# Attention query path: PSUM bank assignment of the q/k/v/chans projections, query evacuation, and the logit products that read the query

A Trainium2 kernel in raw Bass, reviewed for correctness before it was run.

## The reference

~~~python
import numpy as np
import jax
import jax.numpy as jnp
def _softmax(x, axis=-1):
    return jax.nn.softmax(x, axis=axis)
def _gelu(x):
    return jax.nn.gelu(x, approximate=True)
def _silu(x):
    return jax.nn.silu(x)
def _sigmoid(x):
    return jax.nn.sigmoid(x)
def _layernorm(x, axis=-1, eps=1e-05):
    m = jnp.mean(x, axis=axis, keepdims=True)
    v = jnp.var(x, axis=axis, keepdims=True)
    return (x - m) / jnp.sqrt(v + eps)
def _scatter_add(tgt, idx, src, axis=0):
    return tgt.at[idx].add(src)
def _segment_sum(src, seg, n):
    return jax.ops.segment_sum(src, seg, n)
kernel_name = 'mk_conv_preact_d2_conv_nchw256_r4_45886f'
def setup_inputs(seed: int=0):
    np.random.seed(seed)
    _w = jnp.asarray
    def _rec_inputs():
        import jax
        import jax.numpy as jnp
        _gk = jax.random.key(seed)
        x = 7.22e-05 + 1 * jax.random.normal(jax.random.fold_in(_gk, 1), (8, 64, 16, 16), jnp.float32)
        return x
    x = _rec_inputs()
    def _L0_conv_setup():
        import jax, jax.numpy as jnp
        from jax import lax
        import numpy as np
        NUM_HEADS = 8
        KW = 3
        def _avgpool3(x):
            s = lax.reduce_window(x, 0.0, lax.add, (1, 1, KW, KW), (1, 1, 1, 1), ((0, 0), (0, 0), (1, 1), (1, 1)))
            return s / (KW * KW)
        def _unfold3(y):
            B, h, w, C = y.shape
            yp = jnp.pad(y, ((0, 0), (1, 1), (1, 1), (0, 0)))
            return jnp.stack([yp[:, i:i + h, j:j + w, :] for i in range(KW) for j in range(KW)], axis=3)
        key = jax.random.key(seed)
        ks = jax.random.split(key, 9)
        B, C, H, W = (8, 64, 16, 16)
        sd = 0.02
        return {'x': jax.random.normal(ks[0], (B, C, H, W), jnp.float32), 'W_qkv': jax.random.normal(ks[1], (4 * C, C), jnp.float32) * sd, 'b_qkv': jnp.zeros((4 * C,), jnp.float32), 'W1': jax.random.normal(ks[2], (C // 2, C), jnp.float32) * sd, 'b1': jnp.zeros((C // 2,), jnp.float32), 'W2': jax.random.normal(ks[3], (C, C // 2), jnp.float32) * sd, 'b2': jnp.zeros((C,), jnp.float32), 'Wp': jax.random.normal(ks[4], (C, C), jnp.float32) * sd, 'bp': jnp.zeros((C,), jnp.float32)}
    _L0_conv_all = _L0_conv_setup()
    _L0_conv_in = {k: v for k, v in _L0_conv_all.items() if k in ('W_qkv', 'b_qkv', 'W1', 'b1', 'W2', 'b2', 'Wp', 'bp')}
    del _L0_conv_all
    def _L1_conv_setup():
        import jax, jax.numpy as jnp
        import numpy as np
        DG, K, PAD = (4, 3, 1)
        K2 = K * K
        def _mdcn(x, offset, mask, weight):
            B, C, H, W = x.shape
            Cg = C // DG
            off = offset.reshape(B, DG, K2, 2, H, W)
            dy, dx = (off[:, :, :, 0], off[:, :, :, 1])
            m = mask.reshape(B, DG, K2, H, W)
            ki = jnp.repeat(jnp.arange(K), K)
            kj = jnp.tile(jnp.arange(K), K)
            hh = jnp.arange(H, dtype=x.dtype)
            ww = jnp.arange(W, dtype=x.dtype)
            py = hh[None, None, None, :, None] - PAD + ki[None, None, :, None, None] + dy
            px = ww[None, None, None, None, :] - PAD + kj[None, None, :, None, None] + dx
            y0 = jnp.floor(py)
            x0 = jnp.floor(px)
            wy = py - y0
            wx = px - x0
            y0i = y0.astype(jnp.int32)
            x0i = x0.astype(jnp.int32)
            xf = x.reshape(B, DG, Cg, H * W)
            def gather(yi, xi):
                valid = ((yi >= 0) & (yi < H) & (xi >= 0) & (xi < W)).astype(x.dtype)
                idx = jnp.clip(yi, 0, H - 1) * W + jnp.clip(xi, 0, W - 1)
                g = jnp.take_along_axis(xf, idx.reshape(B, DG, 1, K2 * H * W), axis=3)
                return g.reshape(B, DG, Cg, K2, H, W) * valid[:, :, None]
            v = gather(y0i, x0i) * ((1 - wy) * (1 - wx))[:, :, None] + gather(y0i, x0i + 1) * ((1 - wy) * wx)[:, :, None] + gather(y0i + 1, x0i) * (wy * (1 - wx))[:, :, None] + gather(y0i + 1, x0i + 1) * (wy * wx)[:, :, None]
            v = v * m[:, :, None]
            wr = weight.reshape(-1, DG, Cg, K2)
            return jnp.einsum('ogck,bgckhw->bohw', wr, v)
        key = jax.random.key(seed)
        k1, k2, k3, k4 = jax.random.split(key, 4)
        B, C, H, W, O = (2, 64, 50, 50, 64)
        x = jax.random.normal(k1, (B, C, H, W), jnp.float32)
        w_om = jax.random.normal(k2, (DG * 3 * K2, C, K, K), jnp.float32) * 0.01
        b_om = jax.random.normal(k3, (DG * 3 * K2,), jnp.float32) * 0.1
        w_dcn = jax.random.normal(k4, (O, C, K, K), jnp.float32) * (1.0 / np.sqrt(C * K2))
        return {'x': x, 'w_om': w_om, 'b_om': b_om, 'w_dcn': w_dcn}
    _L1_conv_all = _L1_conv_setup()
    _L1_conv_in = {k: v for k, v in _L1_conv_all.items() if k in ('w_om', 'b_om', 'w_dcn')}
    del _L1_conv_all
    return {'x': x, 'L0_conv_W_qkv': _L0_conv_in['W_qkv'], 'L0_conv_b_qkv': _L0_conv_in['b_qkv'], 'L0_conv_W1': _L0_conv_in['W1'], 'L0_conv_b1': _L0_conv_in['b1'], 'L0_conv_W2': _L0_conv_in['W2'], 'L0_conv_b2': _L0_conv_in['b2'], 'L0_conv_Wp': _L0_conv_in['Wp'], 'L0_conv_bp': _L0_conv_in['bp'], 'L1_conv_w_om': _L1_conv_in['w_om'], 'L1_conv_b_om': _L1_conv_in['b_om'], 'L1_conv_w_dcn': _L1_conv_in['w_dcn']}
def reference(x, L0_conv_W_qkv, L0_conv_b_qkv, L0_conv_W1, L0_conv_b1, L0_conv_W2, L0_conv_b2, L0_conv_Wp, L0_conv_bp, L1_conv_w_om, L1_conv_b_om, L1_conv_w_dcn):
    import jax
    import jax.numpy as jnp
    def _L0_conv_ref(x, W_qkv, b_qkv, W1, b1, W2, b2, Wp, bp):
        import jax, jax.numpy as jnp
        from jax import lax
        import numpy as np
        NUM_HEADS = 8
        KW = 3
        def _avgpool3(x):
            s = lax.reduce_window(x, 0.0, lax.add, (1, 1, KW, KW), (1, 1, 1, 1), ((0, 0), (0, 0), (1, 1), (1, 1)))
            return s / (KW * KW)
        def _unfold3(y):
            B, h, w, C = y.shape
            yp = jnp.pad(y, ((0, 0), (1, 1), (1, 1), (0, 0)))
            return jnp.stack([yp[:, i:i + h, j:j + w, :] for i in range(KW) for j in range(KW)], axis=3)
        B, C, H, W = x.shape
        nH = NUM_HEADS
        hd = C // nH
        scale = hd ** (-0.5)
        y = _avgpool3(x).transpose(0, 2, 3, 1)
        qkv = y @ W_qkv.T + b_qkv
        qkv = qkv.reshape(B, H, W, C, 4)
        q, k, v, chans = (qkv[..., 0], qkv[..., 1], qkv[..., 2], qkv[..., 3])
        g = jax.nn.sigmoid(jax.nn.relu(chans @ W1.T + b1) @ W2.T + b2)
        qh = q.reshape(B, H, W, nH, hd)
        kp = _unfold3(k).reshape(B, H, W, KW * KW, nH, hd)
        vp = _unfold3(v).reshape(B, H, W, KW * KW, nH, hd)
        attn = jnp.einsum('bhwnd,bhwknd->bhwnk', qh, kp) * scale
        attn = jax.nn.softmax(attn, axis=-1)
        out = jnp.einsum('bhwnk,bhwknd->bhwnd', attn, vp).reshape(B, H, W, C)
        out = out * g + out
        out = out @ Wp.T + bp
        return out.transpose(0, 3, 1, 2)
    def _L1_conv_ref(x, w_om, b_om, w_dcn):
        import jax, jax.numpy as jnp
        import numpy as np
        DG, K, PAD = (4, 3, 1)
        K2 = K * K
        def _mdcn(x, offset, mask, weight):
            B, C, H, W = x.shape
            Cg = C // DG
            off = offset.reshape(B, DG, K2, 2, H, W)
            dy, dx = (off[:, :, :, 0], off[:, :, :, 1])
            m = mask.reshape(B, DG, K2, H, W)
            ki = jnp.repeat(jnp.arange(K), K)
            kj = jnp.tile(jnp.arange(K), K)
            hh = jnp.arange(H, dtype=x.dtype)
            ww = jnp.arange(W, dtype=x.dtype)
            py = hh[None, None, None, :, None] - PAD + ki[None, None, :, None, None] + dy
            px = ww[None, None, None, None, :] - PAD + kj[None, None, :, None, None] + dx
            y0 = jnp.floor(py)
            x0 = jnp.floor(px)
            wy = py - y0
            wx = px - x0
            y0i = y0.astype(jnp.int32)
            x0i = x0.astype(jnp.int32)
            xf = x.reshape(B, DG, Cg, H * W)
            def gather(yi, xi):
                valid = ((yi >= 0) & (yi < H) & (xi >= 0) & (xi < W)).astype(x.dtype)
                idx = jnp.clip(yi, 0, H - 1) * W + jnp.clip(xi, 0, W - 1)
                g = jnp.take_along_axis(xf, idx.reshape(B, DG, 1, K2 * H * W), axis=3)
                return g.reshape(B, DG, Cg, K2, H, W) * valid[:, :, None]
            v = gather(y0i, x0i) * ((1 - wy) * (1 - wx))[:, :, None] + gather(y0i, x0i + 1) * ((1 - wy) * wx)[:, :, None] + gather(y0i + 1, x0i) * (wy * (1 - wx))[:, :, None] + gather(y0i + 1, x0i + 1) * (wy * wx)[:, :, None]
            v = v * m[:, :, None]
            wr = weight.reshape(-1, DG, Cg, K2)
            return jnp.einsum('ogck,bgckhw->bohw', wr, v)
        om = jax.lax.conv_general_dilated(x, w_om, (1, 1), ((PAD, PAD), (PAD, PAD)), dimension_numbers=('NCHW', 'OIHW', 'NCHW')) + b_om[None, :, None, None]
        o1, o2, mask = jnp.split(om, 3, axis=1)
        offset = jnp.concatenate([o1, o2], axis=1)
        mask = jax.nn.sigmoid(mask)
        return jax.nn.relu(_mdcn(x, offset, mask, w_dcn))
    def _gn(v, G=32, eps=1e-05):
        B_, C_, H_, W_ = v.shape
        g = v.reshape(B_, G, C_ // G, H_, W_)
        m = jnp.mean(g, axis=(2, 3, 4), keepdims=True)
        s = jnp.var(g, axis=(2, 3, 4), keepdims=True)
        return ((g - m) / jnp.sqrt(s + eps)).reshape(v.shape)
    def _ln_c(v, eps=1e-06):
        m = jnp.mean(v, axis=1, keepdims=True)
        s = jnp.var(v, axis=1, keepdims=True)
        return (v - m) / jnp.sqrt(s + eps)
    def _ln_t(v, eps=1e-05):
        m = jnp.mean(v, axis=-1, keepdims=True)
        s = jnp.var(v, axis=-1, keepdims=True)
        return (v - m) / jnp.sqrt(s + eps)
    def _to_tokens(v):
        B_, C_, H_, W_ = v.shape
        return v.reshape(B_, C_, H_ * W_).transpose(0, 2, 1)
    def _from_tokens(t, like):
        B_, C_, H_, W_ = like.shape
        return t.transpose(0, 2, 1).reshape(B_, C_, H_, W_)
    x = x + _L0_conv_ref(_gn(x), L0_conv_W_qkv, L0_conv_b_qkv, L0_conv_W1, L0_conv_b1, L0_conv_W2, L0_conv_b2, L0_conv_Wp, L0_conv_bp)
    x = x + _L1_conv_ref(_gn(x), L1_conv_w_om, L1_conv_b_om, L1_conv_w_dcn)
    return x
_drawn_inputs = setup_inputs
def setup_inputs(seed=0):
    import zlib
    import numpy as np
    out = dict(_drawn_inputs(seed))
    spreads = {'L0_conv_b_qkv': (0.0, 0.301),
     'L0_conv_b1': (0.0, 2.0),
     'L0_conv_b2': (0.0, 2.0),
     'L0_conv_bp': (0.0, 0.1)}
    factors = {'L0_conv_W_qkv': 6.861, 'L0_conv_W1': 64.0, 'L0_conv_W2': 64.0}
    for name, (base, spread) in spreads.items():
        noise = np.random.default_rng([zlib.crc32(name.encode()), seed]).standard_normal(out[name].shape)
        drawn = base * np.exp(spread * noise) if base else spread * noise
        out[name] = jnp.asarray(drawn.astype(out[name].dtype))
    for name, factor in factors.items():
        out[name] = (out[name] * factor).astype(out[name].dtype)
    return out
~~~

## The kernel before

This version passed the check below.

Parts that the change does not touch are left out, as marked.

~~~python
import concourse.bass as bass
from concourse import mybir
from contextlib import ExitStack
B, C, H, W = 8, 64, 16, 16
HW = H * W
HALVES = 2
J = B // HALVES
P = HALVES * C
N = J * HW
ALL = B * HW
TAPS = 9
PH, PW = H + 2, W + 2
HEADS, HD = 8, 8
SCALE = float(HD) ** -0.5
EPS = 1e-5
GC = 2
DG = 4
CG = C // DG
PAIRS = (TAPS + 1) // 2
OM = 3 * DG * TAPS
ND = DG * TAPS
STACK = 3 * ND
STRIP = 4
STRIPS = H // STRIP
WROWS = P // W
REACH = 2
SHIFTS = 5
FIRST_ROW = -(1 + REACH) - WROWS * (SHIFTS // 2)
SROWS = (STRIPS - 1) * STRIP + 2 + WROWS
TROWS = WROWS * (SHIFTS - 1) + SROWS
BANK = 512
OUTS = ALL // BANK
HF = HW // 2
CHUNKS = 3
TC = TAPS // CHUNKS
CONV = [0, 1, 2, 3]
TAPSTEPS = 6
CENTER = SHIFTS // 2
POOL_TAPS = 3
STEPS = 9
T = B * STEPS
RING = 12
HX = 6
LEAD = 4
BLOCKS = 5 * 3
WGROUPS = J * BLOCKS // 4
BY_POOL = (1, 3, 5, 7)
YW = [2 * HW, 2 * HW, HW]
MSLOT = 3 * BANK + 3 * HW
MASKS = {0: {4: 0, 8: 1}, 1: {0: 2, 2: 3, 4: 4, 8: 5}}
CHUNK, VALS = 6, 3
SEL_Y = {1: 0, 3: 1, 7: 2}
FINAL = 5
# ... lines 54 to 71 left out
def bass_local_attention_then_deformable_conv(nc, x, cf, wom, sel16, rows16, out):
    fp32, bf16, fp16 = mybir.dt.float32, mybir.dt.bfloat16, mybir.dt.float16
    i32, u16 = mybir.dt.int32, mybir.dt.uint16
    ALU = mybir.AluOpType
    ACT = mybir.ActivationFunctionType
    AX = mybir.AxisListType
    KEPT = [("gnp", P), ("gnd", P), ("ident", P), ("wfin", PAIRS * C), ("fold", C), ("bias", 8), ("table", SHIFTS)]
    ATTENTION = [("wqkv", 4 * P), ("w1", P), ("w2", P), ("wp", P), ("headsum", 2 * 32)]
    with ExitStack() as ctx:
        def sb(name, shape, dt=fp32):
            return ctx.enter_context(nc.sbuf_tensor(name, shape, dt))
        def sem(name):
            return ctx.enter_context(nc.semaphore(name))
# ... lines 85 to 91 left out
        kept = sb("kept", [P, sum(n for _, n in KEPT)])
        cst = views(kept, *KEPT)
        gnp, gnd, ident, bias, table = (cst[k] for k in ("gnp", "gnd", "ident", "bias", "table"))
        bcast = sb("bcast", [P, (2 * DG + 2 * J) * P], fp16)
        minus_by = sb("minus_by", [P, 2 * DG * P], fp16)
# ... lines 97 to 110 left out
        PAD = J * PH * PW
        vals = sb("vals_attw", [P, 3 * 6 * C])
        cst.update(views(vals, *ATTENTION))
        attw = vals[:, 0:sum(n for _, n in ATTENTION)]
        conv_words = sb("conv_staged", [P, TAPSTEPS * OM + 2 * PAD])
# ... lines 116 to 124 left out
        smp = sb("smp_prod", [P, 2 * RING * BANK])
        prod = smp[:, 0:TAPS * N]
        ATT = [("pooled", N), ("q", N), ("chans", N), ("hidden", N), ("img", PAD), ("kpad", PAD), ("hsum", J * PH * W),
               ("gate", N), ("att", N), ("vpad", PAD), ("dlog", TAPS * HF), ("lmax", HF), ("den", HF)]
        window_words = sb("windows_attention", [P, max(J * BLOCKS * P + 2 * MSLOT, sum(n for _, n in ATT))])
        v = views(window_words, *ATT)
        pooled, q, chans, hidden, img, kpad, hsum, gate, att, vpad, dlog, lmax, den = (v[k] for k, _ in ATT)
        v = views(window_words, ("xs", J * BLOCKS * P), ("masks", 2 * MSLOT))
        xs, masks = v["xs"], v["masks"]
# ... lines 134 to 146 left out
        ps = ctx.enter_context(nc.psum_tensor("ps", [P, 8 * BANK], fp32))
# ... lines 148 to 151 left out
        def padded(t):
            return t[:, :].rearrange("p (j r c) -> p j r c", j=J, r=PH)
        def shifted(t, tap):
            return padded(t)[:, :, tap // 3:tap // 3 + H, tap % 3:tap % 3 + W]
        def halfimages(ap, c):
            return grid(ap)[:, 2 * c:2 * c + 2]
        def grid(ap):
# ... lines 159 to 161 left out
        def transposed(g, d):
            return bank(g % 4)[0:C].rearrange("p (g d c) -> p g d c", d=2, c=CG)[:, :, d]
        def window_groups(g, d):
            rows = xs[d * C:(d + 1) * C, g * BANK:(g + 1) * BANK]
            return rows.rearrange("p (g d c) -> p g d c", d=2, c=CG)[:, :, d]
        def by_matrix(t, a, dp):
            return t[:, (2 * a + dp) * 2 * P:(2 * a + dp + 1) * 2 * P]
        def mask_columns(t, tap):
            return t[:, tap // 2 * P:(tap // 2 + 1) * P].rearrange("p (d e c) -> p e d c", d=DG, e=2)[:, tap % 2]
        def mask_slice(c, k):
            at = c % 2 * MSLOT
            if k < 3:
                return masks[:, at + k * BANK:at + (k + 1) * BANK]
            return masks[:, at + 3 * BANK + (k - 3) * HW:at + 3 * BANK + (k - 2) * HW]
        def mask_of(i, part):
            c, side_ = divmod(i, 2)
            at = c % 2 * MSLOT
            if part < 2:
                m = masks[:, at:at + 3 * BANK].rearrange("p (k i n) -> p k i n", k=3, i=2)[:, :, side_, part * HF:(part + 1) * HF]
            else:
                m = masks[:, at + 3 * BANK:at + MSLOT].rearrange("p (k i n) -> p k i n", k=3, i=2)[:, :, side_]
            return m.rearrange("p k (s n) -> p s k n", s=2)
        s_x = [sem("s_x0"), sem("s_x1")]
        s_cst, s_wom, s_sel, s_rows = sem("s_cst"), sem("s_wom"), sem("s_sel"), sem("s_rows")
        s_zero = sem("s_zero")
        s_bn = sem("s_bn")
        s_kept, s_bcast, s_byd, s_selxd = sem("s_kept"), sem("s_bcast"), sem("s_byd"), sem("s_selxd")
        s_perm, s_wtap, s_wzero, s_wfin = sem("s_perm"), sem("s_wtap"), sem("s_wzero"), sem("s_wfin")
        s_stats, s_pair, s_eps, s_rstd = sem("s_stats"), sem("s_pair"), sem("s_eps"), sem("s_rstd")
        s_pool, s_qkv, s_ev, s_chans = sem("s_pool"), sem("s_qkv"), sem("s_ev"), sem("s_chans")
        s_up, s_hid, s_down, s_gate = sem("s_up"), sem("s_hid"), sem("s_down"), sem("s_gate")
        s_prod, s_prodpool, s_log, s_dlog, s_exp, s_prob, s_hi, s_lo = (sem(n) for n in (
            "s_prod", "s_prodpool", "s_log", "s_dlog", "s_exp", "s_prob", "s_hi", "s_lo"))
        s_pb, s_pv, s_pbcopy, s_pvpool, s_pvsum, s_att, s_attn, s_proj = (sem(n) for n in (
            "s_pb", "s_pv", "s_pbcopy", "s_pvpool", "s_pvsum", "s_att", "s_attn", "s_proj"))
        s_dve = sem("s_dve")
        s_x2, s_x2seq = sem("s_x2"), sem("s_x2seq")
        s_tall, s_dup0, s_dup1 = sem("s_tall"), sem("s_dup0"), sem("s_dup1")
        s_conv, s_omraw, s_om, s_parts = (sem(n) for n in ("s_conv", "s_omraw", "s_om", "s_parts"))
        s_stack = {k: [sem(f"s_{k}stack{n}") for n in range(len(CONV))] for k in "xym"}
        s_amaxed = sem("s_amaxed")
        s_amax, s_amaxT, s_choice = sem("s_amax"), sem("s_amaxT"), sem("s_choice")
        s_spread, s_minus, s_xszero = sem("s_spread"), sem("s_minus"), sem("s_xszero")
        s_staged, s_ybias = sem("s_staged"), sem("s_ybias")
        s_tr, s_xsa, s_xsd = sem("s_tr"), sem("s_xsa"), sem("s_xsd")
        s_mb, s_mask = sem("s_mb"), sem("s_mask")
        s_sely, s_absy, s_hiy, s_uy, s_loy = (sem(n) for n in ("s_sely", "s_absy", "s_hiy", "s_uy", "s_loy"))
        s_selx, s_absx, s_hxa, s_hxp = (sem(n) for n in ("s_selx", "s_absx", "s_hxa", "s_hxp"))
        s_by, s_mult, s_chunk, s_vals, s_fin, s_acc = (sem(n) for n in (
            "s_by", "s_mult", "s_chunk", "s_vals", "s_fin", "s_acc"))
        s_settled = sem("s_settled")
        s_fold, s_y, s_out = sem("s_fold"), sem("s_y"), sem("s_out")
        PER = {s_selx: T, s_absx: T, s_hxa: relu_count(T - 1, False), s_hxp: relu_count(T - 1, True), s_by: T, s_mult: T,
               s_chunk: CHUNK * B, s_vals: VALS * B, s_fin: B, s_acc: B, s_sely: 3 * B, s_absy: 3 * B, s_hiy: 3 * B,
               s_uy: 3 * B, s_loy: 3 * B, s_mb: CHUNK * len(CONV), s_mask: CHUNK * len(CONV), s_tr: WGROUPS,
               s_xsa: (WGROUPS + 1) // 2, s_xsd: WGROUPS // 2}
        def reach(eng, signal, n, it):
            if not isinstance(it, int):
                eng.wait_ge(signal, it * PER[signal] + n)
            elif n > 0:
                eng.wait_ge(signal, n)
        def settled(eng, it):
            if not isinstance(it, int):
                eng.sem_inc(s_settled, 1)
        QKV = [(0, 0), (1, 0), (0, 1), (1, 1), (3, 0), (3, 1), (2, 0), (2, 1)]
        QK = 4
        BORDER = [2, 0, 3, 1] + list(range(4, TAPS))
        PB = [4, 6, 0]
        block = ctx.enter_context(nc.Block())
        @block.sync
        def _(sp):
            for c in range(2):
                sp.dma_start(xin[:, c * BANK:(c + 1) * BANK], x[:, c * BANK:(c + 1) * BANK]).then_inc(s_x[c], 16)
            sp.dma_start(bcast[:, 2 * DG * P:], sel16["bcast"][:, 3 * DG * P:]).then_inc(s_bcast, 16)
            sp.dma_start(womt[:, :], wom).then_inc(s_wom, 16)
            sp.dma_start(selx.bitcast(u16), sel16["selx"]).then_inc(s_selxd, 16)
            by = sel16["bcast"][:, DG * P:3 * DG * P].rearrange("p (g d a q x) -> p g a q d x", g=2, d=2, a=2, q=2)
            for a in range(2):
                for dp in range(2):
                    for half in range(2):
                        dst = by_matrix(bcast, a, dp)[:, half * P:(half + 1) * P].rearrange("p (d x) -> p d x", d=2)
                        sp.dma_start(dst, by[:, dp, a, half]).then_inc(s_byd, 16)
            sp.dma_start(sely[:, :].bitcast(u16), sel16["sely"]).then_inc(s_sel, 16)
            for k in range(3):
                for a in range(2):
                    sp.dma_start(selm[:, k * P + a * C:k * P + (a + 1) * C].bitcast(u16).rearrange("p (d c) -> p d c", d=DG),
                                 mask_columns(sel16["selm"], 3 * a + k)).then_inc(s_sel, 16)
                sp.dma_start(selm[:, 3 * P + k * C:3 * P + (k + 1) * C].bitcast(u16).rearrange("p (d c) -> p d c", d=DG),
                             mask_columns(sel16["selm"], 6 + k)).then_inc(s_sel, 16)
            for k in "xym":
                sp.dma_start(stack[k][STACK:STACK + 2, :].bitcast(u16), rows16["x" if k == "x" else "y"]).then_inc(s_rows, 16)
            sp.wait_ge(s_x2, 2)
            for h in range(HALVES):
                sp.dma_start(x2seq[:, :].rearrange("c (j h n) -> c j h n", j=J, h=HALVES)[:, :, h, :],
                             images(x2)[h * C:(h + 1) * C]).then_inc(s_x2seq, 16)
# ... lines 257 to 268 left out
        def _(pool):
            nc.gpsimd.memset(img[:, :], 0.0).then_inc(s_zero, 1)
            nc.gpsimd.memset(hsum[:, :], 0.0).then_inc(s_zero, 1)
            nc.gpsimd.memset(minushalf[:, :], -0.5).then_inc(s_zero, 1)
            nc.gpsimd.memset(kpad[:, :], 0.0).then_inc(s_zero, 1)
            nc.gpsimd.memset(vpad[:, :], 0.0).then_inc(s_zero, 1)
            nc.gpsimd.memset(wb[:, :], 0.0).then_inc(s_wzero, 1)
# ... lines 276 to 279 left out
            nc.gpsimd.tensor_tensor(rstd[:, :], vareps[:, :], minushalf[:, :], ALU.pow).then_inc(s_rstd, 1)
            pool.wait_ge(s_pool, 2)
            nc.gpsimd.memset(tall[:, :], 0.0).then_inc(s_zero, 1)
            for c in range(2):
                pool.wait_ge(s_ev, 2 + 2 * c)
                for t in range(TAPS - POOL_TAPS, TAPS):
                    nc.gpsimd.tensor_tensor(halfimages(prod[:, t * N:(t + 1) * N], c), halfimages(q[:, :], c),
                                            shifted(kpad, t)[:, 2 * c:2 * c + 2], ALU.mult).then_inc(s_prodpool, 1)
            pool.wait_ge(s_byd, 16 * 8)
            nc.gpsimd.tensor_scalar(minus_by[:, :], bcast[:, 0:2 * DG * P], -1.0, None, ALU.mult).then_inc(s_minus, 1)
            pool.wait_ge(s_log, 2 * TAPS)
            pool.wait_ge(s_down, 2)
            nc.gpsimd.memset(xs[:, :], 0.0).then_inc(s_xszero, 1)
            pool.wait_ge(s_ev, 8)
            for t in range(2):
                pool.wait_ge(s_pbcopy, t + 1)
                nc.gpsimd.tensor_tensor(grid(prod[:, t * N:(t + 1) * N]), grid(prod[:, t * N:(t + 1) * N]),
                                        shifted(vpad, t), ALU.mult).then_inc(s_pvpool, 1)
            pool.wait_ge(s_pvpool, 2)
            nc.gpsimd.tensor_tensor(prod[:, 0:N], prod[:, 0:N], prod[:, N:2 * N], ALU.add).then_inc(s_pvpool, 1)
            pool.wait_ge(s_pv, 6)
            nc.gpsimd.tensor_tensor(prod[:, 6 * N:7 * N], prod[:, 6 * N:7 * N], prod[:, 7 * N:8 * N],
                                    ALU.add).then_inc(s_pvpool, 1)
            pool.wait_ge(s_selxd, 16)
            for dp in range(2):
                for d2 in range(2):
                    at = (2 * dp + d2) * W
                    src = selx.rearrange("p (t c) -> p t c", t=TAPS)[:, :, at:at + W]
                    dst = selx2[:, dp * TAPS * P:(dp + 1) * TAPS * P].rearrange(
                        "p (t d r x) -> p t d r x", t=TAPS, d=2, r=4)[:, :, d2]
                    nc.gpsimd.tensor_copy(dst, src.unsqueeze(2).to_broadcast([STACK + 2, TAPS, 4, W])).then_inc(s_spread, 1)
            pool.wait_ge(s_eps, 2)
            nc.gpsimd.tensor_tensor(rstd[:, :], vareps[:, :], minushalf[:, :], ALU.pow).then_inc(s_rstd, 1)
# ... lines 313 to 346 left out
                with pool.Fori(1, passes) as it:
                    pool.wait_ge(s_acc, it * B)
                    shift = nc.s_assert_within((it - 1) + it // (CENTER + 1), 0, SHIFTS - 1)
                    nc.gpsimd.tensor_copy(images(staged), images(tall)[:, :, bass.ds(shift * (WROWS * W), SROWS * W)]
                                          ).then_inc(s_staged, 1)
                    sampling(it)
        @block.scalar
        def _(act):
            act.dma_start(kept[:, :], cf[:, 0:kept.shape[1]]).then_inc(s_kept, 16)
            act.dma_start(attw, cf[:, kept.shape[1]:]).then_inc(s_cst, 16)
            act.wait_ge(s_kept, 16)
            act.wait_ge(s_zero, 5)
            nc.scalar.copy(by_tap[:, :].rearrange("p (a d c) -> p a d c", a=2, d=DG),
                           ident.rearrange("p (d a c) -> p a d c", a=2, d=DG)).then_inc(s_perm, 1)
            act.wait_ge(s_wtap, 1)
            act.wait_ge(s_wzero, 1)
            lower, upper = slice(0, C), slice(C, P)
            straight = bank(5)[:, 0:PAIRS * C].rearrange("p (k o) -> p k o", o=C)
            swapped = bank(6)[:, 0:PAIRS * C].rearrange("p (k o) -> p k o", o=C)
            wa3 = wa[:, :].rearrange("p (k o) -> p k o", o=C)
            wb3 = wb[:, :].rearrange("p (k h o) -> p k h o", k=3, h=2)
            nc.scalar.copy(wa3[lower, 0:3:2], straight[lower, 0:2]).then_inc(s_wfin, 1)
            nc.scalar.copy(wa3[lower, 1], swapped[lower, 0]).then_inc(s_wfin, 1)
            nc.scalar.copy(wa3[upper, 0:3:2], straight[upper, 1:3]).then_inc(s_wfin, 1)
            nc.scalar.copy(wa3[upper, 1], swapped[upper, 2]).then_inc(s_wfin, 1)
            nc.scalar.copy(wb3[lower, 0:3:2, 0], straight[lower, 3:5]).then_inc(s_wfin, 1)
            nc.scalar.copy(wb3[lower, 1, 0], swapped[lower, 3]).then_inc(s_wfin, 1)
            nc.scalar.copy(wb3[upper, 0:3:2, 1], swapped[upper, 3:5]).then_inc(s_wfin, 1)
            nc.scalar.copy(wb3[upper, 1, 1], straight[upper, 3]).then_inc(s_wfin, 1)
            def out_of_qkv(n):
                t, c = QKV[n]
                dst = {0: halfimages(q[:, :], c), 1: shifted(kpad, 4)[:, 2 * c:2 * c + 2],
                       2: shifted(vpad, 4)[:, 2 * c:2 * c + 2], 3: halfimages(chans[:, :], c)}[t]
                act.wait_ge(s_qkv, n + 1)
                nc.scalar.activation(dst, bank(2 * t + c).rearrange("p (j r c) -> p j r c", j=2, r=H), ACT.Identity,
                                     bias=bias[:, t:t + 1], scale=1.0 / TAPS).then_inc(s_ev, 1)
            for n in range(QK + 2):
                out_of_qkv(n)
            for k in range(CHUNKS):
                act.wait_ge(s_dlog, k + 1)
                e = dlog[:, k * TC * HF:(k + 1) * TC * HF]
                nc.scalar.activation(e, e, ACT.Exp, scale=SCALE).then_inc(s_exp, 1)
            for n in range(QK + 2, len(QKV)):
                out_of_qkv(n)
            for c in range(2):
                act.wait_ge(s_up, c + 1)
                nc.scalar.activation(hidden[:, c * BANK:(c + 1) * BANK], bank(6 + c), ACT.Relu,
                                     bias=bias[:, 4:5]).then_inc(s_hid, 1)
            act.wait_ge(s_chans, 1)
            for c in range(2):
                act.wait_ge(s_down, c + 1)
                nc.scalar.activation(gate[:, c * BANK:(c + 1) * BANK], bank(6 + c), ACT.Tanh, bias=b2half[:, :],
                                     scale=0.5).then_inc(s_gate, 1)
            for k in range(CHUNKS):
                act.wait_ge(s_prob, k + 1)
                cols = slice(k * TC * HF, (k + 1) * TC * HF)
                nc.scalar.copy(phi[:, cols], dlog[:, cols]).then_inc(s_hi, 1)
            for n in range(2):
                pos = BORDER.index(n)
                act.wait_ge(s_pb, pos + 1)
                nc.scalar.copy(prod[:, n * N:(n + 1) * N], bank(PB[pos % 3], 2)).then_inc(s_pbcopy, 1)
            act.wait_ge(s_tall, J)
            act.wait_ge(s_zero, 7)
            source = images(tall)[C:P, :, -FIRST_ROW * W:(-FIRST_ROW + H) * W].rearrange("p j (r c) -> p j r c", r=H)
            nc.scalar.copy(shifted(dup[1], 4)[0:C], source).then_inc(s_dup1, 1)
            nc.scalar.copy(shifted(dup[1], 3)[C:P], source).then_inc(s_dup1, 1)
            def offsets(n):
                act.wait_ge(s_conv, n + 1)
                if n >= 2:
                    act.wait_ge(s_amaxed, n - 1)
                o = om[:, n % 2 * BANK:(n % 2 + 1) * BANK]
                nc.scalar.activation(o, bank(4 + n % 2 * 2)[0:OM], ACT.Identity, bias=bias[0:OM, 7:8]).then_inc(s_omraw, 1)
                act.wait_ge(s_omraw, n + 1)
                nc.scalar.activation(o[0:ND], o[0:ND], ACT.Tanh, scale=0.5).then_inc(s_om, 1)
            def window_out(g, it):
                reach(act, s_tr, g + 1, it)
                for d in range(2):
                    ins = nc.scalar.copy(window_groups(g, d), transposed(g, d))
                ins.then_inc(s_xsa, 1)
            def mask_out(c, k, src, it):
                reach(act, s_mb, CHUNK * c + k + 1, it)
                if c >= 2:
                    reach(act, s_vals, VALS * 2 * (c - 1), it)
                nc.scalar.copy(mask_slice(c, k), src[:, 0:BANK if k < 3 else HW]).then_inc(s_mask, 1)
            def distance_y(i, e, it):
                k, w = 3 * i + e, YW[e]
                reach(act, s_sely, k + 1, it)
                reach(act, s_loy, k - 1, it)
                d = disty[:, k % 2 * BANK:k % 2 * BANK + w]
                nc.scalar.activation(d, bank(7)[:, 0:w], ACT.Abs, bias=ybias[:, :]).then_inc(s_absy, 1)
                reach(act, s_absy, k + 1, it)
                reach(act, s_by, STEPS * (i - 1), it)
                nc.scalar.activation(haty[i % 2][:, e * BANK:e * BANK + w], d, ACT.Relu, bias=1.0,
                                     scale=-1.0).then_inc(s_hiy, 1)
            def distance_x(t, it):
                h = hx[:, t % HX * BANK:(t % HX + 1) * BANK]
# ... lines 443 to 445 left out
                if t % STEPS not in BY_POOL:
                    reach(act, s_absx, t + 1, it)
                    nc.scalar.activation(h, h, ACT.Relu, bias=1.0, scale=-1.0).then_inc(s_hxa, 1)
            def sampling(it):
                for t in range(T):
# ... lines 451 to 494 left out
        def _(dve):
# ... lines 496 to 507 left out
            def norm(src, n):
                dve.wait_ge(s_pair, n)
                link(nc.vector.tensor_copy(pair[:, :], bank(7)[:, 0:4 * J]))
                gap = pair[:, 2 * J:4 * J].rearrange("p (j s) -> p j s", s=2)[:, :, 0]
                var = pair[:, 0:2 * J].rearrange("p (j s) -> p j s", s=2)[:, :, 1]
                link(nc.vector.tensor_tensor(gap2[:, :], gap, gap, ALU.mult))
                nc.vector.scalar_tensor_tensor(vareps[:, :], gap2[:, :], EPS, var, ALU.add, ALU.add).then_inc(s_eps, 1)
                dve.wait_ge(s_rstd, n)
            def normalise(dst, src, j, rows=slice(0, P)):
                return nc.vector.tensor_scalar(dst, grid(src[:, :])[rows, j], pair[rows, 2 * j:2 * j + 1],
                                               rstd[rows, j:j + 1], ALU.subtract, ALU.mult)
            bn = [0]
            for c in range(2):
                dve.wait_ge(s_x[c], 16)
                norm_stats(xin, 2 * c)
            dve.wait_ge(s_zero, 2)
            norm(xin, 1)
            for j in range(J):
                ins = normalise(shifted(img, 4)[:, j], xin, j)
            link(ins)
            for c in range(2):
                im = padded(img)[:, 2 * c:2 * c + 2]
                hs = hsum[:, :].rearrange("p (j r c) -> p j r c", j=J, r=PH)[:, 2 * c:2 * c + 2]
                mid = hs[:, :, 1:H + 1, :]
                po = halfimages(pooled[:, :], c)
                link(nc.vector.tensor_tensor(mid, im[:, :, 1:H + 1, 0:W], im[:, :, 1:H + 1, 1:W + 1], ALU.add))
                link(nc.vector.tensor_tensor(mid, mid, im[:, :, 1:H + 1, 2:W + 2], ALU.add))
                link(nc.vector.tensor_tensor(po, hs[:, :, 0:H, :], hs[:, :, 1:H + 1, :], ALU.add))
                nc.vector.tensor_tensor(po, po, hs[:, :, 2:H + 2, :], ALU.add).then_inc(s_pool, 1)
            dve.wait_ge(s_kept, 16)
            nc.vector.tensor_scalar(b2half[:, :], bias[:, 5:6], 0.5, None, ALU.mult).then_inc(s_chans, 1)
            for c in range(2):
                dve.wait_ge(s_ev, 2 + 2 * c)
                for t in range(TAPS - POOL_TAPS):
                    nc.vector.tensor_tensor(halfimages(prod[:, t * N:(t + 1) * N], c), halfimages(q[:, :], c),
                                            shifted(kpad, t)[:, 2 * c:2 * c + 2], ALU.mult).then_inc(s_prod, 1)
            dve.wait_ge(s_log, 2 * TAPS)
            logits = ps[:, 0:TAPS * HF].rearrange("p (t n) -> p t n", t=TAPS)
            d3 = dlog[:, :].rearrange("p (t n) -> p t n", t=TAPS)
            link(nc.vector.tensor_reduce(lmax[:, :], logits.rearrange("p t n -> p n t"), AX.X, ALU.max))
            for k in range(CHUNKS):
                taps = slice(k * TC, (k + 1) * TC)
                nc.vector.tensor_tensor(d3[:, taps], logits[:, taps], lmax[:, :].unsqueeze(1).to_broadcast([P, TC, HF]),
                                        ALU.subtract).then_inc(s_dlog, 1)
            dve.wait_ge(s_exp, CHUNKS)
            link(nc.vector.tensor_reduce(den[:, :], d3.rearrange("p t n -> p n t"), AX.X, ALU.add))
            link(nc.vector.reciprocal(den[:, :], den[:, :]))
            for k in range(CHUNKS):
                taps = slice(k * TC, (k + 1) * TC)
                nc.vector.tensor_tensor(d3[:, taps], d3[:, taps], den[:, :].unsqueeze(1).to_broadcast([P, TC, HF]),
                                        ALU.mult).then_inc(s_prob, 1)
            for k in range(CHUNKS):
                dve.wait_ge(s_hi, k + 1)
                cols = slice(k * TC * HF, (k + 1) * TC * HF)
                dve.wait_ge(s_prob, k + 1)
                nc.vector.tensor_tensor(plo[:, cols], dlog[:, cols], phi[:, cols], ALU.subtract).then_inc(s_lo, 1)
            dve.wait_ge(s_ev, 8)
            def pv_sum(a, b, n):
                dve.wait_ge(s_pv, n)
                nc.vector.tensor_tensor(prod[:, a * N:(a + 1) * N], prod[:, a * N:(a + 1) * N],
                                        prod[:, b * N:(b + 1) * N], ALU.add).then_inc(s_pvsum, 1)
            for t in range(2, TAPS):
                pos = BORDER.index(t)
                dve.wait_ge(s_pb, pos + 1)
                nc.vector.tensor_tensor(grid(prod[:, t * N:(t + 1) * N]), grid(bank(PB[pos % 3], 2)),
                                        shifted(vpad, t), ALU.mult).then_inc(s_pv, 1)
                if t in (3, 5):
                    pv_sum(t - 1, t, t - 1)
# ... lines 576 to 581 left out
            for c in range(2):
                cols = slice(c * BANK, (c + 1) * BANK)
                dve.wait_ge(s_proj, c + 1)
                nc.vector.scalar_tensor_tensor(x2[:, cols], bank(c), bias[:, 6:7], xin[:, cols], ALU.add,
                                               ALU.add).then_inc(s_x2, 1)
            for c in range(2):
# ... lines 588 to 592 left out
            for part in range(2):
                for j in (2 * part, 2 * part + 1):
                    normalise(shifted(dup[0], 4)[low, j], x2, j, low)
                    ins = normalise(shifted(dup[0], 3)[C:P, j], x2, j, low)
                ins.then_inc(s_dup0, 1)
            for j in range(J):
# ... lines 599 to 637 left out
            def values(i, part, it):
# ... lines 639 to 645 left out
                sums = bank(6 if part == 1 else 4)[:, 0:w].rearrange("p (s k n) -> p s k n", s=2, k=3)
                dst = vals[:, part * w:(part + 1) * w].rearrange("p (s k n) -> p s k n", s=2, k=3)
                nc.vector.tensor_tensor(dst, sums, mask_of(i, part), ALU.mult).then_inc(s_vals, 1)
            def accumulate(i, it):
                reach(dve, s_fin, i + 1, it)
# ... lines 651 to 704 left out
                return acc[rows, :].rearrange("p (h j n) -> p j h n", h=HALVES, j=J)[:, c]
            link(nc.vector.tensor_tensor(sums(last, slice(0, C)), sums(last, slice(0, C)), sums(last, slice(C, P)), ALU.add))
            for n, c in enumerate([last] + list(range(last))):
                if n:
                    dve.wait_ge(s_fold, n)
                src = sums(last, slice(0, C)) if c == last else bank(c)[0:C].rearrange("p (h n) -> p h n", h=HALVES)
                xc = x2seq[:, c * BANK:(c + 1) * BANK].rearrange("p (h n) -> p h n", h=HALVES)
                nc.vector.scalar_tensor_tensor(xc, src, 0.0, xc, ALU.max, ALU.add).then_inc(s_y, 1)
        @block.tensor
        def _(pe):
            def pair_stats(n):
                pe.wait_ge(s_stats, n * J)
                nc.tensor.matmul(bank(7)[:, 0:2 * J], gnp, meanvar[:, :], start=True, stop=True)
                nc.tensor.matmul(bank(7)[:, 2 * J:4 * J], gnd, meanvar[:, :], start=True, stop=True).then_inc(s_pair, 1)
            def dense(dst, w, src, c, signal):
                nc.tensor.matmul(bank(dst + c), w, src[:, c * BANK:(c + 1) * BANK], start=True, stop=True).then_inc(signal, 1)
            def keep_warm(products):
                for _ in range(products):
                    nc.tensor.matmul(bank(3), ident, kept[:, 0:BANK], start=True, stop=True)
            pe.wait_ge(s_kept, 16)
            pair_stats(1)
            pe.wait_ge(s_perm, 1)
            nc.tensor.matmul(bank(5)[:, 0:PAIRS * C], by_tap[:, :], cst["wfin"], start=True, stop=True)
            nc.tensor.matmul(bank(6)[0:C, 0:PAIRS * C], by_tap[:, C:P], cst["wfin"], start=True, stop=True)
            nc.tensor.matmul(bank(6)[C:P, 0:PAIRS * C], by_tap[:, 0:C], cst["wfin"], start=True, stop=True).then_inc(s_wtap, 1)
            keep_warm(2)
            pe.wait_ge(s_cst, 16)
            def qkv(t, c):
                pe.wait_ge(s_pool, c + 1)
                dense(2 * t, cst["wqkv"][:, t * P:(t + 1) * P], pooled, c, s_qkv)
            for t, c in QKV[:QK]:
                qkv(t, c)
            pe.wait_ge(s_ev, QK)
            def logits(t, c, n):
                if t < TAPS - POOL_TAPS:
                    pe.wait_ge(s_prod, n)
                else:
                    pe.wait_ge(s_prodpool, n)
                for part in range(2):
                    for j in (2 * c, 2 * c + 1):
                        ins = nc.tensor.matmul(ps[32 * j:32 * j + 32, t * HF:(t + 1) * HF],
                                               cst["headsum"][:, 32 * part:32 * part + 32],
                                               prod[:, t * N + j * HW + part * HF:][:, 0:HF], start=(part == 0),
                                               stop=(part == 1), skip_group_check=True)
                ins.then_inc(s_log, 1)
            mine = TAPS - POOL_TAPS
            for c in range(2):
                for k in range(POOL_TAPS):
                    logits(2 * k, c, c * mine + 2 * k + 1)
                    logits(2 * k + 1, c, c * mine + 2 * k + 2)
                    logits(mine + k, c, c * POOL_TAPS + k + 1)
            for t, c in QKV[QK:]:
                qkv(t, c)
            for c in range(2):
                pe.wait_ge(s_ev, QK + 1 + c)
                dense(6, cst["w1"], chans, c, s_up)
            for c in range(2):
                pe.wait_ge(s_hid, c + 1)
                dense(6, cst["w2"], hidden, c, s_down)
            keep_warm(2)
            pe.wait_ge(s_ev, len(QKV))
            pe.wait_ge(s_gate, 2)
            pe.wait_ge(s_bcast, 16)
            def pv_total(t, signal, count):
                pe.wait_ge(signal, count)
                for c in range(2):
                    ins = nc.tensor.matmul(bank(2 + c), ident, prod[:, t * N + c * BANK:][:, 0:BANK],
                                           start=(t == 2), stop=(t == 6))
                    if t == 6:
# ... lines 774 to 792 left out
            for c in range(2):
                pe.wait_ge(s_attn, c + 1)
                dense(0, cst["wp"], att, c, s_proj)
            keep_warm(2)
            pair_stats(2)
            keep_warm(4)
            def convolve(n, k):
# ... lines 800 to 808 left out
                ins = nc.tensor.matmul(bank(4 + n % 2 * 2)[0:OM], womt[:, k * OM:(k + 1) * OM],
                                       shifted(dup[h], 3 * ky + 2 * single)[:, j:j + 2], start=(k == 0),
                                       stop=(k == TAPSTEPS - 1))
                if k == TAPSTEPS - 1:
                    ins.then_inc(s_conv, 1)
            def windows(g, src, first_row, it):
# ... lines 815 to 825 left out
                ins.then_inc(s_tr, 1)
            def spread_mask(c, k, dst, it):
                if isinstance(it, int) and k == 0:
                    pe.wait_ge(s_stack["m"][c], 16 * 3)
                src = stack["m"][:, c * BANK:(c + 1) * BANK]
                if k < 3:
                    nc.tensor.matmul(dst, selm[:, k * P:(k + 1) * P], src, start=True, stop=True).then_inc(s_mb, 1)
                    return
                w = selm[:, 3 * P + (k - 3) * C:3 * P + (k - 2) * C]
                for half in range(2):
                    ins = nc.tensor.matmul(dst[half * C:(half + 1) * C, 0:HW], w,
                                           src.rearrange("p (i h n) -> p h i n", i=2, h=2)[:, half], start=True, stop=True)
                ins.then_inc(s_mb, 1)
# ... lines 839 to 1031 left out
            for c in range(OUTS - 1):
                nc.tensor.matmul(bank(c)[0:C].rearrange("p (h n) -> p h n", h=HALVES), cst["fold"],
                                 acc[:, :].rearrange("p (h j n) -> p j h n", h=HALVES, j=J)[:, c], start=True,
                                 stop=True).then_inc(s_fold, 1)
def _layout(a):
# ... lines 1037 to 1064 left out
    bq = a["L0_conv_b_qkv"].reshape(C, 4)
    bias = np.stack([rows(bq[:, t]) for t in range(4)] + [
        rows(a["L0_conv_b1"]), rows(a["L0_conv_b2"]), rows(a["L0_conv_bp"]),
        np.pad(a["L1_conv_b_om"][order], (0, P - OM))], axis=1)
    table = np.tile([-float(WROWS) * (s - CENTER) for s in (2, 0, 1, 3, 4)], (P, 1))
    cf = np.concatenate([gnp, np.eye(P) - gnp, np.eye(P), wfin.reshape(P, -1), np.concatenate([np.eye(C)] * 2), bias, table] + [
        diag(wq[:, t].T) for t in range(4)] + [diag(a["L0_conv_W1"].T), diag(a["L0_conv_W2"].T),
                                               diag(a["L0_conv_Wp"].T), headsum.reshape(P, -1)], axis=1).astype(np.float32)
# ... lines 1073 to 1113 left out
def kernel(**inputs):
# ... lines 1115 to 1119 left out
    d = {k: nc.dram_tensor("in_" + k, v.shape, mybir.dt.from_np(v.dtype), kind="ExternalInput").ap() for k, v in arrays.items()}
    out = nc.dram_tensor("out", (C, ALL), mybir.dt.float32, kind="ExternalOutput").ap()
# ... lines 1122 to 1128 left out
~~~

## The change

The change shortens the path from the query projection to the logit products. ScalarE applies scale and bias to the query in place in PSUM and signals `s_qps`. VectorE then multiplies straight out of PSUM, while a copy to SBUF still serves the GpSimd taps. The query and key projections move to banks 4 to 7, so the query can stay resident while the logits fill banks 0 to 2.

~~~diff
--- before.py
+++ after.py
@@ -187,9 +187,9 @@
         s_bn = sem("s_bn")
         s_kept, s_bcast, s_byd, s_selxd = sem("s_kept"), sem("s_bcast"), sem("s_byd"), sem("s_selxd")
         s_perm, s_wtap, s_wzero, s_wfin = sem("s_perm"), sem("s_wtap"), sem("s_wzero"), sem("s_wfin")
         s_stats, s_pair, s_eps, s_rstd = sem("s_stats"), sem("s_pair"), sem("s_eps"), sem("s_rstd")
-        s_pool, s_qkv, s_ev, s_chans = sem("s_pool"), sem("s_qkv"), sem("s_ev"), sem("s_chans")
+        s_pool, s_qkv, s_qps, s_ev, s_chans = sem("s_pool"), sem("s_qkv"), sem("s_qps"), sem("s_ev"), sem("s_chans")
         s_up, s_hid, s_down, s_gate = sem("s_up"), sem("s_hid"), sem("s_down"), sem("s_gate")
         s_prod, s_prodpool, s_log, s_dlog, s_exp, s_prob, s_hi, s_lo = (sem(n) for n in (
             "s_prod", "s_prodpool", "s_log", "s_dlog", "s_exp", "s_prob", "s_hi", "s_lo"))
         s_pb, s_pv, s_pbcopy, s_pvpool, s_pvsum, s_att, s_attn, s_proj = (sem(n) for n in (
@@ -223,8 +223,9 @@
         def settled(eng, it):
             if not isinstance(it, int):
                 eng.sem_inc(s_settled, 1)
         QKV = [(0, 0), (1, 0), (0, 1), (1, 1), (3, 0), (3, 1), (2, 0), (2, 1)]
+        QKV_BANK = {0: 6, 1: 4, 2: 4, 3: 6}
         QK = 4
         BORDER = [2, 0, 3, 1] + list(range(4, TAPS))
         PB = [4, 6, 0]
         block = ctx.enter_context(nc.Block())
@@ -372,16 +373,25 @@
             nc.scalar.copy(wb3[lower, 0:3:2, 0], straight[lower, 3:5]).then_inc(s_wfin, 1)
             nc.scalar.copy(wb3[lower, 1, 0], swapped[lower, 3]).then_inc(s_wfin, 1)
             nc.scalar.copy(wb3[upper, 0:3:2, 1], swapped[upper, 3:5]).then_inc(s_wfin, 1)
             nc.scalar.copy(wb3[upper, 1, 1], straight[upper, 3]).then_inc(s_wfin, 1)
+            def out_of_q(c):
+                act.wait_ge(s_qkv, 2 * c + 1)
+                nc.scalar.activation(bank(6 + c), bank(6 + c), ACT.Identity, bias=bias[:, 0:1],
+                                     scale=1.0 / TAPS).then_inc(s_qps, 1)
+                out_of_qkv(2 * c + 1)
+                act.wait_ge(s_qps, c + 1)
+                nc.scalar.copy(q[:, c * BANK:(c + 1) * BANK], bank(6 + c)).then_inc(s_ev, 1)
             def out_of_qkv(n):
                 t, c = QKV[n]
-                dst = {0: halfimages(q[:, :], c), 1: shifted(kpad, 4)[:, 2 * c:2 * c + 2],
+                dst = {1: shifted(kpad, 4)[:, 2 * c:2 * c + 2],
                        2: shifted(vpad, 4)[:, 2 * c:2 * c + 2], 3: halfimages(chans[:, :], c)}[t]
                 act.wait_ge(s_qkv, n + 1)
-                nc.scalar.activation(dst, bank(2 * t + c).rearrange("p (j r c) -> p j r c", j=2, r=H), ACT.Identity,
+                nc.scalar.activation(dst, bank(QKV_BANK[t] + c).rearrange("p (j r c) -> p j r c", j=2, r=H), ACT.Identity,
                                      bias=bias[:, t:t + 1], scale=1.0 / TAPS).then_inc(s_ev, 1)
-            for n in range(QK + 2):
+            for c in range(2):
+                out_of_q(c)
+            for n in range(QK, QK + 2):
                 out_of_qkv(n)
             for k in range(CHUNKS):
                 act.wait_ge(s_dlog, k + 1)
                 e = dlog[:, k * TC * HF:(k + 1) * TC * HF]
@@ -536,11 +546,13 @@
                 nc.vector.tensor_tensor(po, po, hs[:, :, 2:H + 2, :], ALU.add).then_inc(s_pool, 1)
             dve.wait_ge(s_kept, 16)
             nc.vector.tensor_scalar(b2half[:, :], bias[:, 5:6], 0.5, None, ALU.mult).then_inc(s_chans, 1)
             for c in range(2):
-                dve.wait_ge(s_ev, 2 + 2 * c)
+                dve.wait_ge(s_qps, c + 1)
+                dve.wait_ge(s_ev, 1 + 2 * c)
                 for t in range(TAPS - POOL_TAPS):
-                    nc.vector.tensor_tensor(halfimages(prod[:, t * N:(t + 1) * N], c), halfimages(q[:, :], c),
+                    nc.vector.tensor_tensor(halfimages(prod[:, t * N:(t + 1) * N], c),
+                                            bank(6 + c).rearrange("p (j r c) -> p j r c", j=2, r=H),
                                             shifted(kpad, t)[:, 2 * c:2 * c + 2], ALU.mult).then_inc(s_prod, 1)
             dve.wait_ge(s_log, 2 * TAPS)
             logits = ps[:, 0:TAPS * HF].rearrange("p (t n) -> p t n", t=TAPS)
             d3 = dlog[:, :].rearrange("p (t n) -> p t n", t=TAPS)
@@ -730,9 +742,9 @@
             keep_warm(2)
             pe.wait_ge(s_cst, 16)
             def qkv(t, c):
                 pe.wait_ge(s_pool, c + 1)
-                dense(2 * t, cst["wqkv"][:, t * P:(t + 1) * P], pooled, c, s_qkv)
+                dense(QKV_BANK[t], cst["wqkv"][:, t * P:(t + 1) * P], pooled, c, s_qkv)
             for t, c in QKV[:QK]:
                 qkv(t, c)
             pe.wait_ge(s_ev, QK)
             def logits(t, c, n):
~~~

## The check

The check is the build for the chip, then a run in the instruction-level simulator with its race detector on. The run must end, and the outputs must be finite and agree with the reference within bounds. The ways it can end:

A. it passes
B. a data race: two accesses to the same memory (SBUF, PSUM or DRAM) that nothing orders, a PSUM bank conflict among them
C. a semaphore race: a wait that different increments can meet, or an increment or clear that is not ordered with a wait and can change what the wait sees
D. deadlock or hang: instructions wait on each other for ever, whether the build finds the cycle, the simulator stops, or the run times out
E. NaN or inf turns up in an output or on the way
F. wrong values: finite, but they differ from the reference by more than the check allows
G. a read of memory that was never written or still holds another tile's data, or an access out of bounds
H. the build refuses the kernel: no space, an operand or instruction that the hardware rules do not allow, or a check of the builder such as low-precision accumulation
I. the chip stops the program with an error

## The review, before the run

**Banks 5 and 6: earlier contents (least trusted).** Before the projections, PE writes the permuted final weights into `bank(5)` and `bank(6)` and raises `s_wtap`. ScalarE reads them as `straight` (bank 5) and `swapped` (bank 6) in eight copies that raise `s_wfin`.

The old map `2 * t + c` put q in banks 0 and 1 and k in banks 2 and 3. Banks 4 to 7 were reused only after `pe.wait_ge(s_ev, QK)`. That wait came after the eight copies in ScalarE's own order, so it protected them.

With `QKV_BANK`, q0 goes to bank 6, k0 to 4, q1 to 7 and k1 to 5, all ahead of that wait. PE's waits between `s_wtap` and q0 are `s_cst` (a DMA issued at the very start) and `s_pool >= 1`.

- `s_pool` comes from VectorE, which depends on `s_x`, `s_zero`, `s_pair` and `s_rstd`.
- `s_rstd` comes from GpSimd after `s_eps`.
- PE's only earlier dependency on ScalarE compute is `s_perm`, raised before the eight copies.

No shown line carries `s_wfin` to PE before q0 or k1. The q0 write is therefore unordered against the `swapped` reads, and the k1 write against the `straight` reads. An order could exist only in omitted GpSimd or VectorE lines. Normalising and pooling on VectorE probably take long enough for the values to come out right, but that is timing and not order.

**Banks 6 and 7: two readers.** `out_of_q(c)` raises `s_qps`, evacuates k (`s_ev` = 1 + 2c), then copies `bank(6 + c)` to `q`. VectorE waits `s_qps >= c + 1` and `s_ev >= 1 + 2 * c`, then reads `bank(6 + c)` six times. The k evacuation releases VectorE at the moment ScalarE starts its copy, so both read the same bank and quadrants together. The PSUM page of the Trainium skill states that two engines on one bank and quadrant collide, read against read included. The old code had VectorE read q from SBUF, so this overlap is new.

**Bank 7.** `pair_stats(1)` writes it and VectorE copies it into `pair` before pooling. q1 waits `s_pool >= 2`, so this is ordered.

**Reuse of banks 6 and 7 by chans.** The logits loop ends at `s_prod` 12 and `s_prodpool` 6, after all VectorE products. `s_ev >= 4` covers ScalarE's copies. Safe.

**Reuse of banks 4 and 5 by v.** Both k evacuations are inside `s_ev >= 4`. Safe.

**Logits.** They occupy 9 × 128 = 1152 columns, banks 0 to 2, which are disjoint from the resident q. `keep_warm` uses bank 3, from which k1 has moved away.

**Semaphore counts.**
- `s_ev` goes k0 = 1, q0 = 2, k1 = 3, q1 = 4, then 5 to 8 for chans and v. GpSimd's `2 + 2 * c` therefore still means both k and q are in SBUF.
- `s_qkv` waits are 1, 2, 3, 4, matching the order of `QKV`.
- `s_qps` has two increments and waits of 1 and 2.
- No cycle: ScalarE needs only PE's first four projections, and PE then waits for ScalarE.

**In-place activation and copy.** The activation output is fp32 in PSUM, which is legal. The following copy waits on `s_qps`, so its read after write is covered.

**Operand rules and shapes.** Each product has one PSUM input and one SBUF input. The bank splits as 2 × 16 × 16 = 512, matching `halfimages`. GpSimd still reads SBUF `q` only.

**Python.** The removed key 0 in `dst` is never looked up, because only n = 1, 3 and 4 to 7 reach `out_of_qkv`. `out_of_q` calls it only after it is defined.

**Numerics.** The scale, bias and fp32 path are unchanged, and the next matmul in each bank uses `start=True`.

Chances: A 13%, B 79%, C 1%, D 1%, E 1%, F 2%, G 1%, H 1%, I 1%.

Forecast: B

## The result

The version failed with a data race.

~~~text
PsumBankConflict: PSUM bank conflict (core 0): PE WRITE(ps) and the earlier Activation READ(ps) both use PSUM bank 6, partitions 0-31, and nothing orders them: the earlier instruction is Activation instruction #9 and engine PE is only synchronized with Activation instructions through #3. Two engines may not access one 2048-byte PSUM bank within the same 32-partition quadrant at the same time, reads included and whether or not their bytes overlap (here partitions 0-63 on Activation and 0-127 on PE): the bank is one single-ported RAM per partition and the hardware does not arbitrate. On trn2 the NEFF runs to completion and NRT reports TRAINIUM_NC_ERROR_TYPE_PSUM_COLLISION (NRT_EXEC_COMPLETED_WITH_ERR, code 1004), a colliding read can return corrupted data and a colliding Activation or DVE write is mostly dropped; measured for every pairing of a PE write, an Activation read or write and a DVE read or write in one block, clean across quadrants and across banks. Order the two with a semaphore wait, or put them on different banks. (neuron-cc's scheduler fences such pairs, in a pass concourse does not run; Tile serializes the accesses to each PSUM bank.)
Prior Instruction I-869 : ACT TensorCopy out=[dt.float32@wb_set+128:[[384, 64], [1, 64]]] in=[dt.float32@ps_set+3264:[[4096, 64], [1, 64]]]  update:S[s_wfin]++1
Current Instruction I-3664 :  PE Matmult wait:S[s_pool]>=1 out=[dt.float32@ps_set+3072:[[4096, 128], [1, 512]]] in=[dt.float32@windows_attention_set:[[12592, 128], [1, 512]], dt.float32@vals_attw_set:[[1152, 128], [1, 128]]] start_tensor_calc=True stop_tensor_calc=True tile_size=(128, 128) tile_position=(0, 0)  update:S[s_qkv]++1
~~~

## The repair

A later version passed the same check. Against the failing version:

~~~diff
--- before.py
+++ after.py
@@ -356,20 +356,20 @@
             act.dma_start(kept[:, :], cf[:, 0:kept.shape[1]]).then_inc(s_kept, 16)
             act.dma_start(attw, cf[:, kept.shape[1]:]).then_inc(s_cst, 16)
             act.wait_ge(s_kept, 16)
             act.wait_ge(s_zero, 5)
             nc.scalar.copy(by_tap[:, :].rearrange("p (a d c) -> p a d c", a=2, d=DG),
                            ident.rearrange("p (d a c) -> p a d c", a=2, d=DG)).then_inc(s_perm, 1)
             act.wait_ge(s_wtap, 1)
             act.wait_ge(s_wzero, 1)
             lower, upper = slice(0, C), slice(C, P)
-            straight = bank(5)[:, 0:PAIRS * C].rearrange("p (k o) -> p k o", o=C)
-            swapped = bank(6)[:, 0:PAIRS * C].rearrange("p (k o) -> p k o", o=C)
+            straight = bank(1)[:, 0:PAIRS * C].rearrange("p (k o) -> p k o", o=C)
+            swapped = bank(2)[:, 0:PAIRS * C].rearrange("p (k o) -> p k o", o=C)
             wa3 = wa[:, :].rearrange("p (k o) -> p k o", o=C)
             wb3 = wb[:, :].rearrange("p (k h o) -> p k h o", k=3, h=2)
             nc.scalar.copy(wa3[lower, 0:3:2], straight[lower, 0:2]).then_inc(s_wfin, 1)
             nc.scalar.copy(wa3[lower, 1], swapped[lower, 0]).then_inc(s_wfin, 1)
             nc.scalar.copy(wa3[upper, 0:3:2], straight[upper, 1:3]).then_inc(s_wfin, 1)
             nc.scalar.copy(wa3[upper, 1], swapped[upper, 2]).then_inc(s_wfin, 1)
             nc.scalar.copy(wb3[lower, 0:3:2, 0], straight[lower, 3:5]).then_inc(s_wfin, 1)
             nc.scalar.copy(wb3[lower, 1, 0], swapped[lower, 3]).then_inc(s_wfin, 1)
             nc.scalar.copy(wb3[upper, 0:3:2, 1], swapped[upper, 3:5]).then_inc(s_wfin, 1)
@@ -541,20 +541,19 @@
                 mid = hs[:, :, 1:H + 1, :]
                 po = halfimages(pooled[:, :], c)
                 link(nc.vector.tensor_tensor(mid, im[:, :, 1:H + 1, 0:W], im[:, :, 1:H + 1, 1:W + 1], ALU.add))
                 link(nc.vector.tensor_tensor(mid, mid, im[:, :, 1:H + 1, 2:W + 2], ALU.add))
                 link(nc.vector.tensor_tensor(po, hs[:, :, 0:H, :], hs[:, :, 1:H + 1, :], ALU.add))
                 nc.vector.tensor_tensor(po, po, hs[:, :, 2:H + 2, :], ALU.add).then_inc(s_pool, 1)
             dve.wait_ge(s_kept, 16)
             nc.vector.tensor_scalar(b2half[:, :], bias[:, 5:6], 0.5, None, ALU.mult).then_inc(s_chans, 1)
             for c in range(2):
-                dve.wait_ge(s_qps, c + 1)
-                dve.wait_ge(s_ev, 1 + 2 * c)
+                dve.wait_ge(s_ev, 2 + 2 * c)
                 for t in range(TAPS - POOL_TAPS):
                     nc.vector.tensor_tensor(halfimages(prod[:, t * N:(t + 1) * N], c),
                                             bank(6 + c).rearrange("p (j r c) -> p j r c", j=2, r=H),
                                             shifted(kpad, t)[:, 2 * c:2 * c + 2], ALU.mult).then_inc(s_prod, 1)
             dve.wait_ge(s_log, 2 * TAPS)
             logits = ps[:, 0:TAPS * HF].rearrange("p (t n) -> p t n", t=TAPS)
             d3 = dlog[:, :].rearrange("p (t n) -> p t n", t=TAPS)
             link(nc.vector.tensor_reduce(lmax[:, :], logits.rearrange("p t n -> p n t"), AX.X, ALU.max))
             for k in range(CHUNKS):
@@ -730,21 +729,21 @@
                 nc.tensor.matmul(bank(7)[:, 2 * J:4 * J], gnd, meanvar[:, :], start=True, stop=True).then_inc(s_pair, 1)
             def dense(dst, w, src, c, signal):
                 nc.tensor.matmul(bank(dst + c), w, src[:, c * BANK:(c + 1) * BANK], start=True, stop=True).then_inc(signal, 1)
             def keep_warm(products):
                 for _ in range(products):
                     nc.tensor.matmul(bank(3), ident, kept[:, 0:BANK], start=True, stop=True)
             pe.wait_ge(s_kept, 16)
             pair_stats(1)
             pe.wait_ge(s_perm, 1)
-            nc.tensor.matmul(bank(5)[:, 0:PAIRS * C], by_tap[:, :], cst["wfin"], start=True, stop=True)
-            nc.tensor.matmul(bank(6)[0:C, 0:PAIRS * C], by_tap[:, C:P], cst["wfin"], start=True, stop=True)
-            nc.tensor.matmul(bank(6)[C:P, 0:PAIRS * C], by_tap[:, 0:C], cst["wfin"], start=True, stop=True).then_inc(s_wtap, 1)
+            nc.tensor.matmul(bank(1)[:, 0:PAIRS * C], by_tap[:, :], cst["wfin"], start=True, stop=True)
+            nc.tensor.matmul(bank(2)[0:C, 0:PAIRS * C], by_tap[:, C:P], cst["wfin"], start=True, stop=True)
+            nc.tensor.matmul(bank(2)[C:P, 0:PAIRS * C], by_tap[:, 0:C], cst["wfin"], start=True, stop=True).then_inc(s_wtap, 1)
             keep_warm(2)
             pe.wait_ge(s_cst, 16)
             def qkv(t, c):
                 pe.wait_ge(s_pool, c + 1)
                 dense(QKV_BANK[t], cst["wqkv"][:, t * P:(t + 1) * P], pooled, c, s_qkv)
             for t, c in QKV[:QK]:
                 qkv(t, c)
             pe.wait_ge(s_ev, QK)
             def logits(t, c, n):
~~~

## Which parts matter

Each of these was run through the same check:

- only the part of the repair at lines 365 to 366 (from `straight = bank(5)[:, 0:PAIRS * C].rearrange("p (k o) -> p k o", o=C)`) of the failing version: read memory that it had not written, or went out of bounds ("RuntimeError: Attempt to read data for psum tensor ps (id: 1) accessed memory that's uninitialized")
- only the part of the repair at lines 550 to 551 (from `dve.wait_ge(s_qps, c + 1)`) of the failing version: failed with a data race, as before
- only the part of the repair at lines 739 to 741 (from `nc.tensor.matmul(bank(5)[:, 0:PAIRS * C], by_tap[:, :], cst["wfin"], s`) of the failing version: read memory that it had not written, or went out of bounds ("RuntimeError: Attempt to read data for psum tensor ps (id: 1) accessed memory that's uninitialized")
- the repair without its part at lines 365 to 366 (from `straight = bank(5)[:, 0:PAIRS * C].rearrange("p (k o) -> p k o", o=C)`) of the failing version: read memory that it had not written, or went out of bounds ("RuntimeError: Attempt to read data for psum tensor ps (id: 1) accessed memory that's uninitialized")
- the repair without its part at lines 550 to 551 (from `dve.wait_ge(s_qps, c + 1)`) of the failing version: failed with a data race ("PsumBankConflict: PSUM bank conflict (core 0): DVE READ(ps) and the earlier Activation READ(ps) both use PSUM bank 6, partitions 0-31, and nothing orders them: the earlier instruction is Activation instruction #14 and engine DVE is only synchronized with Activation instructions through #13. Two engines may not access one 2048-byte PSUM bank within the same 32-partition quadrant at the same time, reads included and whether or not their bytes overlap (here partitions 0-127 on Activation and 0-127 on DVE): the bank is one single-ported RAM per partition and")
- the repair without its part at lines 739 to 741 (from `nc.tensor.matmul(bank(5)[:, 0:PAIRS * C], by_tap[:, :], cst["wfin"], s`) of the failing version: read memory that it had not written, or went out of bounds ("RuntimeError: Attempt to read data for psum tensor ps (id: 1) accessed memory that's uninitialized")

## Why

**The fault.** PE first builds the permuted final weights in `bank(5)` and `bank(6)` and raises `s_wtap`. ScalarE then reads both banks in eight copies, as `straight` and `swapped`, each raising `s_wfin`. PE does not wait for `s_wfin` before the projections.

Before the change the first projections went to banks 0 to 3, by `dense(2 * t, ...)`. Banks 4 to 7 were reused only after `pe.wait_ge(s_ev, QK)`. ScalarE raises `s_ev` after the eight copies in its own order, so that wait covered them. With `QKV_BANK = {0: 6, 1: 4, 2: 4, 3: 6}`, q of half 0 goes to bank 6, ahead of that wait.

**The message, by count.**
- The matmul writes `ps_set+3072`, which is 6 × 512, for 512 columns. It waits for `s_pool` >= 1 and updates `s_qkv`: it is the first q projection.
- The ScalarE read is at `ps_set+3264` = 3072 + 3 × 64, written to `wb_set+128`. That is `nc.scalar.copy(wb3[lower, 1, 0], swapped[lower, 3])`.
- Counting ScalarE's two DMA starts and the `by_tap` copy as #1 to #3, this copy is #9. PE is synchronised through #3 because `s_perm` is the last ScalarE compute signal it has taken (`s_cst` comes from a DMA that ScalarE starts earlier). `s_pool` brings nothing newer.
- The next copy, #10, reads the upper partitions, so #9 is the last earlier read of bank 6 in partitions 0-31.

The k projection of half 1 into bank 5 has the same gap against the `straight` reads. No printed message names that pair.

**A second fault behind it.** ScalarE's #12 is the in-place activation of q, #13 the k evacuation and #14 the copy of bank 6 into `q`. VectorE waited for `s_qps` >= 1 and `s_ev` >= 1, which covers #12 and #13. It then read `bank(6 + c)` while #14 could still be reading it. The run of the repair without lines 550 to 551 reports exactly this pair: VectorE against Activation #14, synchronised through #13.

**What the repair does.** It has two independent cures, and both are needed.
- Lines 365 to 366 and 739 to 741 move the weight scratch to banks 1 and 2, reader and writer together. In the code shown, those banks are next written by the logits, after `pe.wait_ge(s_ev, QK)`, so the old protection returns. Either half alone makes ScalarE read a bank that PE had not filled, and those runs stop on uninitialised PSUM.
- Lines 550 to 551 become `dve.wait_ge(s_ev, 2 + 2 * c)`. The second `s_ev` increment of each half is the copy to `q` itself, and it comes after the `s_qps` activation on the same engine, so dropping the `s_qps` wait loses nothing. This part alone still failed with the race as before.

Both are real cures: they use another bank or a completed signal, and silence nothing. No part of the repair is idle.

The price is that VectorE again waits for the same count as before the change, so the early start from PSUM is given up. No run shows the effect on time.

A wait by PE on `s_wfin` >= 8 before the first projection should also order the weight reads, perhaps at the cost of a stall (not run). The evidence does not settle how close in time the accesses come.

## On a chip

Yes, whenever the accesses overlap in time: the Trainium skill's PSUM page reports a hardware collision error for every pairing of two engines on one bank and quadrant, reads against reads included, with colliding reads mostly returning wrong data. If VectorE is already waiting, its read is released just as ScalarE comes to its copy, so overlap is likely then; but VectorE pools the second half before it waits for the first, and may arrive later. For the PE write, the normalisation and pooling that come first may keep the accesses apart. No run above measures either.

## The review in hindsight

The review was right. The deciding step listed PE's waits between `s_wtap` and the first q projection and found that its "only earlier dependency on ScalarE compute is `s_perm`, raised before the eight copies". The tool says the same with its synchronisation through #3, and names bank 6.

The review also found the second fault, the VectorE read of `bank(6 + c)` against ScalarE's copy to `q`. The run of the repair without lines 550 to 551 confirmed it, down to the k evacuation being the last ScalarE instruction that VectorE had waited for.

It left open that an omitted line might order the weight reads; the message closes that. Its remark that normalising and pooling "probably take long enough for the values to come out right" remains unmeasured.

## What to carry to other kernels

When a change gives a matmul output another PSUM bank, list the last readers of the new bank's earlier contents and find the wait that carries their completion to PE. A wait that protected the old map may now stand after the write. When a second engine starts to read a bank directly, count reads against reads too: its reads have to be ordered against the other engine's reads of the same bank and quadrant, not only after the write. After finding one conflict keep going, since here a second lay behind the first and each needed its own cure.
